# A change to a kernel

A Trainium2 kernel in raw Bass. Each change is traced through the code before it is run; then its result is given, and at the end why.

## The inputs

From the reference program:

~~~python
kernel_name = 'mk_seq_postln_d1_jaxref_r8_d9f477'
~~~

The reference program's inputs, by name, type and shape:

~~~text
L0_attn_u: float32 [4, 1024, 256]
L0_attn_W_in: float32 [1288, 256]
L0_attn_conv_w: float32 [768, 1, 4]
L0_attn_conv_b: float32 [768]
L0_attn_dt_bias: float32 [8]
L0_attn_A_log: float32 [8]
L0_attn_D: float32 [8]
L0_attn_norm_w: float32 [512]
L0_attn_W_out: float32 [256, 512]
L0_ffn_gate_w: float32 [16, 256]
L0_ffn_sgate_w: float32 [1, 256]
L0_ffn_w13: float32 [16, 352, 256]
L0_ffn_w2: float32 [16, 256, 176]
L0_ffn_shared_gate_up_w: float32 [1408, 256]
L0_ffn_shared_down_w: float32 [256, 704]
~~~

## The kernel

This version passes the check below. Parts that the changes do not touch are left out, as marked.

~~~python
from contextlib import ExitStack
import concourse.bass as bass
from concourse import mybir
F32 = mybir.dt.float32
F32R = mybir.dt.float32r
I32 = mybir.dt.int32
U32 = mybir.dt.uint32
ALU = mybir.AluOpType
ACT = mybir.ActivationFunctionType
AX = mybir.AxisListType
P = 128
DM = 256
KD = DM // P
DI = 512
KI = DI // P
NS = 128
NH = 8
HD = DI // NH
CONV = DI + 2 * NS
NG = CONV // P
# ... lines 21 to 33 stand in the diff
NSL = 704 // FI
REGION = NC * P + P
TILES = NC * TOPK + NE
RING = 8
YROW = DM + 2 * TOPK
# ... lines 39 to 44 left out
def met(count):
    return START + count
def primed(count):
    return 16 + count
def prime(pool, kept, sems):
    for j, s in enumerate(sems):
        pool.dma_start(kept.spare[j:j + 1, :], kept.padrow[0:1, 0:1]).then_inc(s, 16)
def start(nc, sems):
    with nc.Block() as block:
        @block.sync
        def _(sp):
            for s in sems:
                sp.sem_inc(s, START)
class Steps:
    def __init__(self, eng, sem, base=0):
        self.eng, self.sem, self.base, self.n = eng, sem, base, 0
    def done(self, ins, apart=False):
        self.n += 1
        ins.then_inc(self.sem, 1)
        self.eng.wait_ge(self.sem, self.base + self.n)
        if apart:
            waits_end(self.eng)
# ... lines 67 to 73 left out
def bc(ap, where, shape):
    return ap.unsqueeze(where).to_broadcast(shape)
def build(nc, uT, u, w_in, conv_w, conv_b, dt_bias, a_log, d_skip, norm_w, w_out, gate, up, down, out):
    with ExitStack() as whole:
        def keep(name, shape, dt=F32):
            return whole.enter_context(nc.sbuf_tensor(name, shape, dt))
        kept = Kept(
# ... lines 81 to 91 left out
            banks=[whole.enter_context(nc.psum_tensor(f"bank{i}", [P, 512], F32)) for i in range(8)],
# ... lines 93 to 96 left out
def mamba(nc, kept, uT, u, w_in, conv_w, conv_b, dt_bias, a_log, d_skip, norm_w, w_out, gate, up, down):
    ident, ones, half, place = kept.ident, kept.ones, kept.half, kept.place
    PA, PX, PG, PD, PY, PO = kept.banks[0:2], kept.banks[2], kept.banks[3], kept.banks[4:6], kept.banks[6], kept.banks[7]
    with ExitStack() as ctx:
        def sb(name, shape, dt=F32):
            return ctx.enter_context(nc.sbuf_tensor(name, shape, dt))
        looped = []
        def sem(name):
            looped.append(once(name))
# ... lines 106 to 115 stand in the diff
        dtb = sb("dtb", [P, NH])
        ah = sb("ah", [P, NH])
        dsk = sb("dsk", [P, NH])
# ... lines 119 to 137 stand in the diff
        xs = sb("xs", [P, DI])
        xD = sb("xD", [P, DI])
# ... lines 140 to 146 stand in the diff
        state = sb("state", [P, DI])
        ss = sb("ss", [P, 1])
        msq = sb("msq", [P, 1])
        rms = sb("rms", [P, 1])
        res = sb("res", [P, DM])
        bst = sb("bst", [P, 6])
        mv = sb("mv", [P, 2])
        vare = sb("vare", [P, 1])
# ... lines 155 to 161 stand in the diff
        topi = sb("topi", [P, 8], U32)
        chf = sb("chf", [P, TOPK])
# ... lines 164 to 176 left out
        gs = sb("gs", [P, 2, FI])
        hb = sb("hb", [P, 2, FI])
        hT = sb("hT", [HF, 2, 2, P])
# ... lines 180 to 185 stand in the diff
        acc_out = [sem("acc_out0"), sem("acc_out1")]
        padded = once("padded_end")
        pa_made = sem("pa_made")
# ... lines 189 to 194 left out
        dA_ready = sem("dA_ready")
# ... lines 196 to 203 left out
        dAw_ready = sem("dAw_ready")
        diff_made = sem("diff_made")
# ... lines 206 to 209 left out
        z_made = sem("z_made")
# ... lines 211 to 216 left out
        yg_ready = sem("yg_ready")
# ... lines 218 to 222 left out
        res_ready = sem("res_ready")
        var_ready = sem("var_ready")
# ... lines 225 to 231 stand in the diff
        mask_ready = sem("mask_ready")
        rank_made = sem("rank_made")
# ... lines 234 to 238 left out
        hT_ready = sem("hT_ready")
        dn_made = sem("dn_made")
# ... lines 241 to 250 stand in the diff
            return slice(c * w, c * w + w)
        def heads(ap):
            return ap.rearrange("p (h d) -> p h d", h=NH)
        def over(ap):
            return bc(ap, 2, [P, NH, HD])
        def uses(more):
# ... lines 257 to 271 left out
        def bank_of(key, more):
            return PA[plans[more].index(key) % 2]
        def wait_pa(pe, b, key, more):
# ... lines 275 to 285 left out
            turn(BATCH - 1, False)
        start(nc, looped)
# ... lines 288 to 298 stand in the diff
                    for c in range(CH + 1):
                        if c < CH:
                            sp.wait_ge(res_ready, met(b * CH + max(c - 1, 0)))
                            sp.dma_start(ut[:, c % 2], u[bass.ds(b * SEQ + c * P, P), :]).then_inc(u_in[c % 2], 16)
                        if more and c in (QB - 1, CH - 1):
                            k = c // QB
                            sp.wait_ge(z_made, met(b * CH + c + 1))
                            sp.dma_start(uTb[:, k], uT[:, :, bass.ds((b + 1) * SEQ + k * BLK, BLK)]).then_inc(uT_in[k], 16)
                        if c:
                            sp.wait_ge(acc_ready, met(b * CH + c))
# ... lines 309 to 311 left out
                sp.dma_start(kept.x_rows[NE * REGION:NE * REGION + P, :], kept.padrow[:]).then_inc(padded, 16)
                for j in range(2):
                    sp.wait_ge(acc_out[j], met(NC // 2 * 16))
                sp.wait_ge(padded, 16)
            @block.gpsimd
            def _(pool):
                pool.memset(ident[:], 0.0).then_inc(pool_own, 1)
                pool.memset(incl[:], 1.0).then_inc(pool_own, 1)
                pool.memset(later[:], 1.0).then_inc(pool_own, 1)
# ... lines 321 to 330 left out
                pool.memset(kept.padrow[:, DM + TOPK:DM + 2 * TOPK], -1.0).then_inc(consts, 1)
# ... lines 332 to 337 left out
                pool.affine_select(out=later[:], in_=later[:], compare_op=ALU.is_ge, fill=0.0, base=-1,
# ... lines 339 to 342 left out
                pool.wait_ge(loaded, 16 * LOADS)
                prime(pool, kept, scattered)
# ... lines 345 to 352 stand in the diff
                        if c < CH:
# ... lines 354 to 356 left out
                            pool.tensor_tensor(heads(xs[:]), heads(xtok[:, c % 2]), over(din[:, at(c, NH)]),
# ... lines 358 to 360 left out
                            else:
                                pool.wait_ge(yg_ready, met(b * CH))
# ... lines 363 to 366 left out
                        if 0 < c < CH:
                            pool.wait_ge(y1_ready, met(b * (CH - 1) + c))
                            pool.wait_ge(yg_ready, met(b * CH + c))
                            pool.tensor_tensor(y2[:], y1[:], xD[:], ALU.add).then_inc(y2_ready, 1)
# ... lines 371 to 385 left out
                    if more:
# ... lines 387 to 390 left out
            def _(pe):
# ... lines 392 to 408 stand in the diff
                    pe.wait_ge(dA_ready, met(b + 1))
                    for j, m in enumerate((incl, later, ones)):
                        mm = pe.matmul(PX[:, at(1 + j, CH * NH)], m[:], dA[:], start=True, stop=True)
                    mm.then_inc(sums_made, 1)
                def turn(b, more):
# ... lines 414 to 428 stand in the diff
                        pe.wait_ge(hT_ready, met(n))
                        for j in range(2):
                            mm = pe.transpose(PG[0:HF, DM + j * P:DM + (j + 1) * P], hb[:, s % 2, at(j, HF)], ident[:])
                        mm.then_inc(hT_made, 1)
                    def slice_down(c, s):
                        pe.wait_ge(hT_ready, met((b * CH + c) * NSL + s + 1))
                        if s == 0:
                            pe.wait_ge(acc_ready, met(b * CH + c))
                        for j in range(2):
                            mm = pe.matmul(PO[:, 0:DM], hT[:, s % 2, j], sdn[:, s, j],
                                           start=s == 0 and j == 0, stop=s == NSL - 1 and j == 1)
                        if s == NSL - 1:
                            mm.then_inc(dn_made, 1)
                    def rank(c):
                        pe.wait_ge(mask_ready, met(b * CH + c + 1))
                        pe.matmul(PY[:, RANK:RANK + NE], before[:], mask[:], start=True, stop=True)
                        pe.matmul(PY[:, TOT:TOT + NE], ones[:], mask[:], start=True, stop=True).then_inc(rank_made, 1)
                    for c in range(CH + 1):
                        n = b * CH + c
                        k, q = c // QB, c % QB
                        if c < CH:
                            pe.wait_ge(xc_ready, met((b * 2 + k + 1) * NG))
                            pe.wait_ge(ygT_ready, met(n))
                            pe.wait_ge(dec_ready, met(b + 1))
                            for j in range(KI):
                                mm = pe.transpose(PX[:, at(j)], xc[:, k, j, at(q)], ident[:])
                            mm.then_inc(xT_made, 1)
                            pe.wait_ge(hT_ready, met((b * CH + max(c - 1, 0)) * NSL))
                            pe.wait_ge(gm_ready, met(n))
# ... lines 458 to 470 stand in the diff
                            project_turn(0, NG - 1)
                        if c:
                            pe.wait_ge(x1_ready, met(n))
                            for d in range(KD):
                                mm = pe.transpose(PY[:, DM + d * P:DM + (d + 1) * P], x1[:, (c - 1) % 2, at(d)], ident[:])
                            mm.then_inc(x1T_made, 1)
                        if more and c == CH:
# ... lines 478 to 491 stand in the diff
                        if c < CH:
                            if c:
                                pe.wait_ge(E_ready, met(2 * n + 1))
                                pe.matmul(PD[0][:], xc[:, k, GC, at(q)], state[:], start=True, stop=True).then_inc(inter_made, 1)
                            pe.wait_ge(rank_read, met(n))
                            for h in range(NH):
                                if h % 4 == 0:
                                    pe.wait_ge(M_ready, met(2 * n + 1 + h // 4))
                                mm = pe.matmul(PY[:, at(h, HD)], M[:, h], xtok[:, c % 2, at(h, HD)],
                                               start=True, stop=True)
                            mm.then_inc(y_made, 1)
                            pe.wait_ge(xs_ready, met(n + 1))
                            pe.wait_ge(btok_ready, met(n + 1))
                            pe.matmul(PD[1][:], btok[:, c % 2], xs[:], start=True, stop=True).then_inc(st_made, 1)
# ... lines 506 to 513 left out
                        if c < CH:
                            pe.wait_ge(yg_ready, met(n + 1))
                            for j in range(KI):
                                mm = pe.transpose(PX[:, at(j)], yg[:, at(j)], ident[:])
                            mm.then_inc(ygT_made, 1)
# ... lines 519 to 521 left out
                        if c < CH:
                            pe.wait_ge(ygT_ready, met(n + 1))
                            for j in range(KI):
                                mm = pe.matmul(PY[:, 0:DM], ygT[:, at(j)], wout[:, j], start=j == 0, stop=j == KI - 1)
                            mm.then_inc(o_made, 1)
# ... lines 527 to 529 left out
                        if c < QB - 1:
                            project_turn(1, 2 * c)
                            project_turn(1, 2 * c + 1)
                        if more and QB <= c < CH:
                            project_turn(0, c - QB)
# ... lines 535 to 540 stand in the diff
                    project(PA[g % 2], 0, g)
                sum_decays(0)
                turns(pe, turn)
# ... lines 544 to 550 stand in the diff
                    if k == 0:
                        act.copy(raw[:, 1, g, 0:HALO], bank[:, BLK - HALO:BLK])
                    act.copy(raw[:, k, g, HALO:HALO + BLK], bank[:]).then_inc(raw_in, 1)
                def conv_silu(b, k, g):
                    act.wait_ge(conv_made, met((b * 2 + k) * NG + g + 1))
# ... lines 556 to 559 left out
                def decays(b):
                    act.wait_ge(sums_made, met(b + 1))
                    act.activation(dec[:].rearrange("p a n -> p (a n)"), PX[:, CH * NH:4 * CH * NH], ACT.Exp).then_inc(dec_ready, 1)
                def turn(b, more):
# ... lines 564 to 568 left out
                    def slice_silu(c, s):
                        act.wait_ge(pa_made, met(made(("up", c, s))))
                        act.wait_ge(h_ready, met(b * CH * NSL + max(c * NSL + s - 1, 0)))
                        act.activation(gs[:, s % 2], bank_of(("up", c, s), more)[:, 0:FI], ACT.Silu).then_inc(gs_ready, 1)
                    def slice_copy(c, s):
# ... lines 574 to 577 left out
                        act.copy(hT[:, s % 2].rearrange("p j t -> p (j t)"), PG[0:HF, DM:2 * DM]).then_inc(hT_ready, 1)
                    for c in range(CH + 1):
                        n = b * CH + c
                        if c < CH:
                            act.wait_ge(xT_made, met(n + 1))
                            act.wait_ge(y_made, met(b * CH + max(c - 1, 0)))
                            act.wait_ge(yg_ready, met(b * CH + max(c - 1, 0)))
                            act.copy(xtok[:, c % 2], PX[:]).then_inc(xtok_ready, 1)
# ... lines 586 to 588 left out
                            act.copy(btok[:, c % 2], PG[:, P:2 * P]).then_inc(btok_ready, 1)
                            act.wait_ge(M_ready, met(2 * n))
                            for j in range(2):
                                act.wait_ge(diff_made, met(2 * n + j + 1))
                                act.activation(E[:, 4 * j:4 * j + 4].rearrange("p h t -> p (h t)"), PD[j][:],
                                               ACT.Exp).then_inc(E_ready, 1)
                        if more and c == CH:
                            dt_exponent(b + 1)
                            raw_turn(0, NG - 2)
                            raw_turn(0, NG - 1)
# ... lines 599 to 605 stand in the diff
                            act.activation(ex[:], lg[:, 0:NE], ACT.Exp, bias=negm[:], accum_out=ez[:])
                            act.activation(e4[:], top[:, 0:TOPK], ACT.Exp, bias=negm[:])
                            act.activation(eg[:], lg[:, NE:NE + 1], ACT.Exp, scale=-1.0).then_inc(rex_ready, 1)
                        if c < CH:
# ... lines 610 to 615 stand in the diff
                            slice_copy(c - 1, 0)
                            slice_silu(c - 1, 2)
                            slice_copy(c - 1, 1)
                            slice_silu(c - 1, 3)
                        if c < CH:
                            act.wait_ge(ygT_made, met(n + 1))
                            act.wait_ge(o_made, met(n))
                            act.copy(ygT[:], PX[:]).then_inc(ygT_ready, 1)
                        if c:
                            slice_copy(c - 1, 2)
                        if c < CH:
                            act.wait_ge(yg_ready, met(n + 1))
                            act.wait_ge(rms_ready, met(n))
                            act.activation(ysq[:], yg[:], ACT.Square, accum_out=ss[:]).then_inc(ss_ready, 1)
# ... lines 630 to 634 left out
                        if more and c > QB:
                            conv_silu(b + 1, 0, c - QB - 1)
                        if c < QB - 1:
                            raw_turn(1, 2 * c)
                            raw_turn(1, 2 * c + 1)
                        if more and QB <= c < CH:
                            raw_turn(0, c - QB)
# ... lines 642 to 647 stand in the diff
                for g in range(NG):
                    conv_silu(0, 0, g)
                decays(0)
# ... lines 651 to 659 stand in the diff
                    w = dve.tensor_scalar(wout[:, j], wout[:, j], nw[:, j:j + 1], None, ALU.mult)
                w.then_inc(setup, 1)
# ... lines 662 to 664 left out
                for j in range(2):
                    w = dve.tensor_scalar(x1[:, j, YROW:ODD], tok_p[:], float(TOPK), float((j - 2) * P * TOPK), ALU.mult, ALU.add)
                w.then_inc(setup, 1)
                dve.wait_ge(setup, 5)
                def conv(own, b, k, g):
                    dve.wait_ge(raw_in, met((b * 2 + k) * NG + g + 1))
# ... lines 671 to 690 left out
                def softplus(own, b):
                    dve.wait_ge(dt_exp, met(b + 1))
                    own.done(dve.tensor_scalar(t0, e, 2.0, None, ALU.add))
# ... lines 694 to 696 left out
                    own.done(dve.tensor_scalar(pl, r2, 1.0 / 17, None, ALU.mult))
                    for odd in (15, 13, 11, 9, 7, 5, 3):
# ... lines 699 to 713 stand in the diff
                        own.done(dve.tensor_copy(lg[:], PY[:, 0:NE + 1]), apart=True)
                        own.done(dve.max(top[:], lg[:, 0:NE]))
# ... lines 716 to 718 left out
                        dve.tensor_copy(x1[:, c % 2, DM + TOPK:DM + 2 * TOPK], chf[:])
                        own.done(dve.tensor_tensor(oh[:], bc(kept.iota_e[:], 1, [P, TOPK, NE]),
                                                   bc(chf[:], 2, [P, TOPK, NE]), ALU.is_equal))
                        dve.tensor_reduce(mask[:], oh[:].rearrange("p k e -> p e k"), AX.X, ALU.add).then_inc(mask_ready, 1)
# ... lines 723 to 728 left out
                    def give_slots(c):
# ... lines 730 to 733 left out
                        dve.tensor_tensor(place[:], PY[:, TOT:TOT + NE], place[:], ALU.add).then_inc(rank_read, 1)
# ... lines 735 to 737 left out
                    def hidden(c, s):
                        n = (b * CH + c) * NSL + s
                        dve.wait_ge(gs_ready, met(n + 1))
                        dve.wait_ge(hT_made, met(b * CH * NSL + max(c * NSL + s - 1, 0)))
                        dve.tensor_tensor(hb[:, s % 2], gs[:, s % 2], bank_of(("up", c, s), more)[:, FI:2 * FI],
                                          ALU.mult).then_inc(h_ready, 1)
                    for c in range(CH + 1):
                        n = b * CH + c
                        if c < CH:
                            dve.wait_ge(g_made, met(n + 1))
                            dve.tensor_tensor(gm[:], PG[:, 0:P], incl[:], ALU.mult).then_inc(gm_ready, 1)
# ... lines 749 to 754 stand in the diff
                                                               ALU.mult, ALU.mult)
                                if h % 4 == 3:
                                    ins.then_inc(M_ready, 1)
# ... lines 758 to 763 stand in the diff
                            weigh(c - 1)
# ... lines 765 to 770 stand in the diff
                                              ALU.mult).then_inc(y1_ready, 1)
                        if c:
                            hidden(c - 1, 0)
                            hidden(c - 1, 1)
# ... lines 775 to 785 stand in the diff
                                dve.wait_ge(st_made, met(n + 1))
                                dve.tensor_tensor(state[:], PD[1][:], state[:], ALU.add).then_inc(state_ready, 1)
                            else:
                                dve.wait_ge(st_made, met(n + 1))
                                dve.tensor_copy(state[:], PD[1][:]).then_inc(state_ready, 1)
# ... lines 791 to 803 left out
                        if c < CH:
# ... lines 805 to 807 left out
                            dve.scalar_tensor_tensor(res[:], PY[:, 0:DM], rms[:], ut[:, c % 2], ALU.mult,
                                                     ALU.add).then_inc(res_ready, 1)
# ... lines 810 to 812 left out
                            dve.tensor_scalar(vare[:], mv[:, 1:2], EPS, None, ALU.add).then_inc(var_ready, 1)
# ... lines 814 to 817 left out
                            own.done(dve.tensor_scalar(x1[:, c % 2, YROW:ODD], x1[:, c % 2, YROW:ODD],
                                                       float(2 * P * TOPK), None, ALU.add))
                        if c:
                            dve.wait_ge(dn_made, met(n))
                            dve.wait_ge(x1_ready, met(n))
                            dve.wait_ge(acc_out[(c - 1) % 2], met((b * (CH // 2) + (c - 1) // 2) * 16))
                            dve.scalar_tensor_tensor(acc[:, (c - 1) % 2], PO[:, 0:DM], sg[:, 1:2], x1[:, (c - 1) % 2, 0:DM],
# ... lines 825 to 837 stand in the diff
def experts(nc, kept, up, down):
    pX, pU, pH, pO = (kept.banks[2 * j:2 * j + 2] for j in range(4))
    with ExitStack() as ctx:
        def sb(name, shape, dt=F32):
            return ctx.enter_context(nc.sbuf_tensor(name, shape, dt))
        def sem(name):
            return ctx.enter_context(nc.semaphore(name))
        UP, DOWN = KD * 2 * FI, 2 * DM
        STAGE = 3
        W = UP + DOWN
        we = sb("we", [P, 2, NE * W], F32R)
        raw = sb("raw_e", [P, STAGE, W])
# ... lines 850 to 908 left out
        with nc.Block() as block:
            @block.sync
            def _(sp):
                for e in range(NE):
                    if e >= STAGE:
                        sp.wait_ge(lo13_ready, e - STAGE + 1)
                        sp.wait_ge(lo2_ready, e - STAGE + 1)
                    sp.dma_start(raw[:, e % STAGE, 0:UP], up[:, e].rearrange("p k n -> p (k n)")).then_inc(raw_in[e % STAGE], 16)
# ... lines 917 to 930 left out
            def _(pool):
# ... lines 932 to 937 left out
                for e in range(NE):
                    pool.wait_ge(raw_in[e % STAGE], (e // STAGE + 1) * 32)
                    pool.wait_ge(hi2_ready, e + 1)
                    hi, lo, whole = split2(e)
# ... lines 942 to 952 left out
            def _(pe):
# ... lines 954 to 958 left out
                def product(out, x, rows, at_col, width, lo_ready, t):
                    def term(j, a, b, **flags):
                        return pe.matmul(out, x[:, a, j * P:(j + 1) * P], we[0:rows, b, bass.ds(at_col + j * width, width)], **flags)
                    for j in range(2):
                        term(j, 0, 0, start=j == 0, stop=False)
                        term(j, 0, 1, start=False, stop=False)
                    pe.wait_ge(lo_ready, t + 1)
                    term(0, 1, 0, start=False, stop=False)
                    return term(1, 1, 0, start=False, stop=True)
                def turn_rows(t, k, turn):
                    pe.wait_ge(x_in[k], turn * 16 + 16)
                    for d in range(KD):
                        mm = pe.transpose(pX[k % 2][:, d * P:(d + 1) * P], xr[:, k, d * P:(d + 1) * P], kept.ident[:])
# ... lines 972 to 975 left out
                def turn_hidden(t, k):
                    pe.wait_ge(h_ready, t + 1)
                    for j in range(2):
                        mm = pe.transpose(pH[k % 2][0:HF, j * P:(j + 1) * P], hb[:, k % 2, j * HF:(j + 1) * HF], kept.ident[:])
# ... lines 980 to 986 left out
                at = {}
# ... lines 988 to 995 left out
                def steps(turn, last):
                    at = {0: columns_of(RING * turn)}
# ... lines 998 to 1013 left out
                at = steps(TILES // RING - 1, True)
# ... lines 1015 to 1018 left out
            def _(act):
# ... lines 1020 to 1027 left out
                def gate(t, k):
# ... lines 1029 to 1063 left out
            def _(dve):
# ... lines 1065 to 1067 left out
                def lo_weights(experts_of):
                    for e in experts_of:
                        dve.wait_ge(raw_in[e % STAGE], (e // STAGE + 1) * 32)
                        dve.wait_ge(hi13_ready, e + 1)
                        hi, lo, whole = split13(e)
# ... lines 1073 to 1135 left out
def combine(nc, kept, out):
    TB = 4
    NB = NC // TB
    with ExitStack() as ctx:
        def sb(name, shape, dt=F32):
            return ctx.enter_context(nc.sbuf_tensor(name, shape, dt))
        def sem(name):
            return ctx.enter_context(nc.semaphore(name))
# ... lines 1144 to 1167 left out
        with nc.Block() as block:
            @block.sync
            def _(sp):
                for i in range(NB):
# ... lines 1172 to 1175 left out
                    sp.dma_start(xb[:, i % IN], block_rows(kept.base, i, 1)).then_inc(xb_in[i % IN], 16)
                for j in range(2):
                    sp.wait_ge(written[j], NB // 2 * 16)
            @block.vector
            def _(dve):
                def add_four(i):
                    y = ys[:, i % IN]
                    dve.wait_ge(ys_in[i % IN], (i // IN + 1) * 16)
                    dve.tensor_tensor(y[:, :, 0:2], y[:, :, 0:2], y[:, :, 2:4], ALU.add).then_inc(pairs_ready, 1)
                    dve.wait_ge(pairs_ready, i + 1)
                    dve.tensor_tensor(y[:, :, 0], y[:, :, 0], y[:, :, 1], ALU.add).then_inc(four_ready, 1)
                def stats(i):
# ... lines 1188 to 1196 left out
                    dve.tensor_scalar(vare[:, i % 2], mv[:, i % 2, :, 1], EPS, None, ALU.add).then_inc(var_ready, 1)
# ... lines 1198 to 1211 left out
            def _(pool):
                for i in range(NB):
# ... lines 1214 to 1217 left out
                    pool.tensor_tensor(sm[:, i % 2], ys[:, i % IN, :, 0], xb[:, i % IN], ALU.add).then_inc(sum_ready, 1)
# ... lines 1219 to 1233 left out
def kernel(**inputs):
# ... lines 1235 to 1238 left out
    def halves(w, p):
        return w.T.reshape(w.shape[1] // p, p, w.shape[0]).transpose(1, 0, 2)
# ... lines 1241 to 1246 left out
    laid = {
        "uT": halves(u, P),
        "u": u,
        "w_in": halves(a["L0_attn_W_in"], P),
        "conv_w": a["L0_attn_conv_w"].reshape(NG, P, TAPS).transpose(1, 0, 2),
        "conv_b": a["L0_attn_conv_b"].reshape(NG, P).T,
        "dt_bias": np.broadcast_to(a["L0_attn_dt_bias"], (P, NH)),
        "a_log": np.broadcast_to(a["L0_attn_A_log"], (P, NH)),
# ... lines 1255 to 1261 stand in the diff
    nc = bacc.Bacc("TRN2", target_bir_lowering=False, num_devices=1)
    arrays = {f"in_{k}": np.ascontiguousarray(v) for k, v in laid.items()}
    args = [nc.dram_tensor(k, v.shape, F32, kind="ExternalInput").ap() for k, v in arrays.items()]
    out = nc.dram_tensor("out_dram", (tokens, DM), F32, kind="ExternalOutput").ap()
# ... lines 1266 to 1268 left out
~~~

## The check

Each version is built for the chip and then run in the instruction-level simulator with its race detector on. The run must end, and the outputs must be finite and agree with the reference within bounds. A version can fail by a data race, a semaphore race, a deadlock, NaN or inf, wrong values, a read of memory that it has not written, or a refusal by the build. The simulator fills memory that was never written with NaN and refuses most reads of bytes that still belong to an earlier tile.

## Change 1, to the kernel above

~~~diff
--- before.py
+++ after.py
@@ -21,13 +21,15 @@
 GB, GC = KI, KI + 1
 TAPS = 4
 HALO = TAPS - 1
-PROJ = 2 * DI + 2 * NS + NH
+WIDE = 2 * DI + 2 * NS
+PROJ = WIDE + NH
 BATCH, SEQ = 4, 1024
 CH = SEQ // P
 NC = BATCH * CH
 BLK = 512
 QB = BLK // P
 NE = 16
+GATES = NE + 2
 TOPK = 4
 FI = 176
 HF = FI // 2
@@ -106,10 +108,12 @@
             return looped[-1]
         def once(name):
             return ctx.enter_context(nc.semaphore(name))
-        win = sb("win", [P, KD, PROJ])
+        win = sb("win", [P, 2, KD, WIDE], F32R)
+        wdt = sb("wdt", [P, KD, NH])
         wout = sb("wout", [P, KI, DM])
-        gw = sb("gw", [P, KD, NE + 1])
-        sup = sb("sup", [P, NSL, KD, 2 * FI])
+        gw = sb("gw", [P, 2, KD, GATES], F32R)
+        graw = sb("graw", [P, KD, GATES])
+        sup = sb("sup", [P, 2, NSL, KD, 2 * FI], F32R)
         sdn = sb("sdn", [HF, NSL, 2, DM])
         cw = sb("cw", [P, NG, TAPS])
         cb = sb("cb", [P, NG])
@@ -119,19 +123,22 @@
         nw = sb("nw", [P, KI])
         incl = sb("incl", [P, P])
         later = sb("later", [P, P])
+        laterr = sb("laterr", [P, P], F32R)
         before = sb("before", [P, P])
         uTb = sb("uTb", [P, 2, KD, BLK])
+        us = sb("us", [P, 2, 2, KD, BLK], F32R)
         ut = sb("ut", [P, 2, DM])
         raw = sb("raw", [P, 2, NG, HALO + BLK])
         xc = sb("xc", [P, 2, NG, BLK])
         dtw = sb("dtw", [P, 8, CH * NH])
         dts = sb("dts", [P, CH * NH])
         dA = sb("dA", [P, CH * NH])
+        dAs = sb("dAs", [P, 2, CH * NH], F32R)
         dec = sb("dec", [P, 3, CH * NH])
         din = sb("din", [P, CH * NH])
         xtok = sb("xtok", [P, 2, DI])
         btok = sb("btok", [P, 2, NS])
-        dAw = sb("dAw", [P, NH, P])
+        dAw = sb("dAw", [P, 2, NH, P], F32R)
         gm = sb("gm", [P, P])
         E = sb("E", [P, NH, P])
         M = sb("M", [P, NH, P])
@@ -140,7 +147,6 @@
         zs = sb("zs", [P, DI])
         y1 = sb("y1", [P, DI])
         y2 = sb("y2", [P, DI])
-        y3 = sb("y3", [P, DI])
         yg = sb("yg", [P, DI])
         ysq = sb("ysq", [P, DI])
         ygT = sb("ygT", [P, DI])
@@ -155,7 +161,7 @@
         rstd = sb("rstd", [P, 1])
         x1 = sb("x1", [P, 2, XW])
         acc = sb("acc", [P, 2, DM])
-        x1T = sb("x1T", [P, 2, KD, P])
+        x1T = sb("x1T", [P, 2, 2, KD, P], F32R)
         tok_p = sb("tok_p", [P, 1])
         lg = sb("lg", [P, NE + 1])
         top = sb("top", [P, 8])
@@ -180,6 +186,8 @@
         loaded = once("loaded")
         consts = once("consts")
         setup = once("setup")
+        whi_ready = once("whi_ready")
+        wlo_ready = once("wlo_ready")
         uT_in = [sem("uT_in0"), sem("uT_in1")]
         u_in = [sem("u_in0"), sem("u_in1")]
         scattered = [once("scattered0"), once("scattered1")]
@@ -225,7 +233,10 @@
         std_ready = sem("std_ready")
         x1_ready = sem("x1_ready")
         x1T_made = sem("x1T_made")
-        x1T_ready = sem("x1T_ready")
+        x1hi_ready = sem("x1hi_ready")
+        x1lo_ready = sem("x1lo_ready")
+        uhi_ready = sem("uhi_ready")
+        ulo_ready = sem("ulo_ready")
         lg_made = sem("lg_made")
         lg_ready = sem("lg_ready")
         rex_ready = sem("rex_ready")
@@ -241,10 +252,15 @@
         acc_ready = sem("acc_ready")
         dve_own = once("dve_own")
         pool_own = once("pool_own")
+        stage = raw[:].rearrange("p a g n -> p (a g n)")
+        win_raw = stage[:, 0:KD * PROJ]
+        sup_raw = stage[:, KD * PROJ:KD * PROJ + NSL * KD * 2 * FI]
+        parted = ((win, win_raw.rearrange("p (k n) -> p k n", k=KD)[:, :, 0:WIDE]),
+                  (sup, sup_raw.rearrange("p (s k n) -> p s k n", s=NSL, k=KD)), (gw, graw[:]))
         LOADS = 14
         CONSTS = 11
-        DVE_BASE = 1 + 15 + NG * (TAPS - 1)
-        DVE_TURN = 15 + 2 * NG * (TAPS - 1) + CH * (11 + 3) + CH + CH - 1
+        DVE_BASE = 2 + 17 + NG * (TAPS - 1)
+        DVE_TURN = 17 + 2 * NG * (TAPS - 1) + CH * (11 + 3) + CH + CH - 1
         POOL_BASE = 5
         POOL_TURN = CH + CH - 1
         def at(c, w=P):
@@ -288,11 +304,13 @@
         with nc.Block() as block:
             @block.sync
             def _(sp):
-                for t, src in ((win, w_in), (cw, conv_w), (cb, conv_b), (dtb, dt_bias), (ah, a_log),
-                               (dsk, d_skip), (nw, norm_w), (wout, w_out), (gw, gate), (sdn, down[:, NE:])):
+                sp.dma_start(win_raw, w_in.rearrange("p k n -> p (k n)")).then_inc(loaded, 16)
+                for t, src in ((cw, conv_w), (cb, conv_b), (dtb, dt_bias), (ah, a_log),
+                               (dsk, d_skip), (nw, norm_w), (wout, w_out), (graw, gate), (sdn, down[:, NE:])):
                     sp.dma_start(t[:], src).then_inc(loaded, 16)
                 for s in range(NSL):
-                    sp.dma_start(sup[:, s], up[:, NE + s]).then_inc(loaded, 16)
+                    n = KD * 2 * FI
+                    sp.dma_start(sup_raw[:, s * n:(s + 1) * n], up[:, NE + s].rearrange("p k n -> p (k n)")).then_inc(loaded, 16)
                 for k in range(2):
                     sp.dma_start(uTb[:, k], uT[:, :, k * BLK:(k + 1) * BLK]).then_inc(uT_in[k], 16)
                 def turn(b, more):
@@ -345,8 +363,9 @@
                 def spread(b, c):
                     pool.wait_ge(dA_ready, met(b + 1))
                     pool.wait_ge(diff_made, met((b * CH + c) * 2))
-                    pool.tensor_tensor(dAw[:], bc(incl[:], 1, [P, NH, P]),
-                                       bc(dA[:, at(c, NH)], 2, [P, NH, P]), ALU.mult).then_inc(dAw_ready, 1)
+                    for part in range(2):
+                        pool.tensor_tensor(dAw[:, part], bc(incl[:], 1, [P, NH, P]),
+                                           bc(dAs[:, part, at(c, NH)], 2, [P, NH, P]), ALU.mult).then_inc(dAw_ready, 1)
                 def turn(b, more):
                     own = Steps(pool, pool_own, POOL_BASE + b * POOL_TURN)
                     for c in range(CH + 1):
@@ -392,17 +411,24 @@
                 pe.wait_ge(consts, CONSTS)
                 pe.wait_ge(loaded, 16 * LOADS)
                 pe.wait_ge(setup, 5)
+                pe.wait_ge(wlo_ready, len(parted) + 1)
+                def product(out, left, right):
+                    for d in range(KD):
+                        for a in range(2):
+                            pe.matmul(out, left(0, d), right(a, d), start=d == 0 and a == 0, stop=False)
+                    for d in range(KD):
+                        mm = pe.matmul(out, left(1, d), right(0, d), start=False, stop=d == KD - 1)
+                    return mm
                 def project(bank, k, g):
-                    for d in range(KD):
-                        mm = pe.matmul(bank[:], win[:, d, at(NG - 2 + g)], uTb[:, k, d, :], start=d == 0, stop=d == KD - 1)
-                    mm.then_inc(pa_made, 1)
+                    product(bank[:], lambda a, d: win[:, a, d, at(NG - 2 + g)],
+                            lambda a, d: us[:, k, a, d, :]).then_inc(pa_made, 1)
                 def project_dt(b):
                     pe.wait_ge(uT_in[0], met(b * 16 + 16))
                     pe.wait_ge(uT_in[1], met(b * 16 + 16))
                     pe.wait_ge(ygT_ready, met(b * CH))
                     for c in range(CH):
                         for d in range(KD):
-                            mm = pe.matmul(PX[:, at(c, NH)], uTb[:, c // QB, d, at(c % QB)], win[:, d, PROJ - NH:PROJ],
+                            mm = pe.matmul(PX[:, at(c, NH)], uTb[:, c // QB, d, at(c % QB)], wdt[:, d],
                                            start=d == 0, stop=d == KD - 1)
                     mm.then_inc(dt_proj, 1)
                 def sum_decays(b):
@@ -414,15 +440,12 @@
                     def project_turn(k, g):
                         key = ("raw", k, g)
                         wait_pa(pe, b, key, more)
-                        if k == 0:
-                            pe.wait_ge(uT_in[0], met(b * 16 + 32))
+                        pe.wait_ge(ulo_ready, met(b * 2 + (2 if k else 3)))
                         project(bank_of(key, more), k, g)
                     def slice_up(c, s):
                         wait_pa(pe, b, ("up", c, s), more)
-                        for d in range(KD):
-                            mm = pe.matmul(bank_of(("up", c, s), more)[:, 0:2 * FI], x1T[:, c % 2, d], sup[:, s, d],
-                                           start=d == 0, stop=d == KD - 1)
-                        mm.then_inc(pa_made, 1)
+                        product(bank_of(("up", c, s), more)[:, 0:2 * FI], lambda a, d: x1T[:, c % 2, a, d],
+                                lambda a, d: sup[:, a, s, d]).then_inc(pa_made, 1)
                     def slice_turn(c, s):
                         n = (b * CH + c) * NSL + s
                         pe.wait_ge(h_ready, met(n + 1))
@@ -458,13 +481,15 @@
                             pe.transpose(PG[:, P:2 * P], xc[:, k, GB, at(q)], ident[:])
                             pe.matmul(PG[:, 0:P], xc[:, k, GB, at(q)], xc[:, k, GC, at(q)],
                                       start=True, stop=True).then_inc(g_made, 1)
-                            pe.wait_ge(dAw_ready, met(n + 1))
+                            pe.wait_ge(dAw_ready, met(2 * n + 2))
                             if c:
                                 pe.wait_ge(y1_ready, met(b * (CH - 1) + c - 1))
                             pe.wait_ge(state_ready, met(n))
                             for j in range(2):
-                                pe.matmul(PD[j][:], later[:], dAw[:, 4 * j:4 * j + 4],
-                                          start=True, stop=True).then_inc(diff_made, 1)
+                                for part in range(2):
+                                    mm = pe.matmul(PD[j][:], laterr[:], dAw[:, part, 4 * j:4 * j + 4],
+                                                   start=part == 0, stop=part == 1)
+                                mm.then_inc(diff_made, 1)
                         if more and c == CH:
                             project_dt(b + 1)
                             project_turn(0, NG - 2)
@@ -478,14 +503,13 @@
                             sum_decays(b + 1)
                         if c < CH:
                             pe.wait_ge(xtok_ready, met(n + 1))
-                            for d in range(KD):
-                                mm = pe.matmul(PX[:], uTb[:, k, d, at(q)], win[:, d, 0:DI], start=d == 0, stop=d == KD - 1)
-                            mm.then_inc(z_made, 1)
-                        if c:
-                            pe.wait_ge(x1T_ready, met(n))
-                            for d in range(KD):
-                                mm = pe.matmul(PY[:, 0:NE + 1], x1T[:, (c - 1) % 2, d], gw[:, d], start=d == 0, stop=d == KD - 1)
-                            mm.then_inc(lg_made, 1)
+                            pe.wait_ge(ulo_ready, met(b * 2 + k + 1))
+                            product(PX[:], lambda a, d: us[:, k, a, d, at(q)],
+                                    lambda a, d: win[:, a, d, 0:DI]).then_inc(z_made, 1)
+                        if c:
+                            pe.wait_ge(x1lo_ready, met(n))
+                            product(PY[:, 0:GATES], lambda a, d: x1T[:, (c - 1) % 2, a, d],
+                                    lambda a, d: gw[:, a, d]).then_inc(lg_made, 1)
                             slice_up(c - 1, 0)
                             slice_up(c - 1, 1)
                             rank(c - 1)
@@ -535,6 +559,7 @@
                         if c:
                             slice_down(c - 1, 3)
                 project_dt(0)
+                pe.wait_ge(ulo_ready, met(1))
                 for g in range(NG):
                     if g >= 2:
                         pe.wait_ge(raw_in, met(g - 1))
@@ -544,7 +569,13 @@
             @block.scalar
             def _(act):
                 act.wait_ge(loaded, 16 * LOADS)
+                for part, whole in parted:
+                    act.copy(part[:, 0], whole).then_inc(whi_ready, 1)
                 act.activation(E[:, 0, 0:NH], ah[:], ACT.Exp).then_inc(setup, 1)
+                act.wait_ge(dve_own, 2)
+                def u_hi(b, k):
+                    act.wait_ge(uT_in[k], met(b * 16 + 16))
+                    act.copy(us[:, k, 0], uTb[:, k]).then_inc(uhi_ready, 1)
                 def raw_copy(bank, b, k, g, made):
                     act.wait_ge(pa_made, met(made))
                     act.wait_ge(conv_made, met(b * 2 * NG + k * NG))
@@ -599,7 +630,7 @@
                         if c:
                             act.wait_ge(x1T_made, met(n))
                             act.wait_ge(dn_made, met(b * CH + max(c - 2, 0)))
-                            act.copy(x1T[:, (c - 1) % 2].rearrange("p k t -> p (k t)"), PY[:, DM:2 * DM]).then_inc(x1T_ready, 1)
+                            act.copy(x1T[:, (c - 1) % 2, 0].rearrange("p k t -> p (k t)"), PY[:, DM:2 * DM]).then_inc(x1hi_ready, 1)
                             if more and c == CH:
                                 decays(b + 1)
                             act.wait_ge(lg_ready, met(n))
@@ -610,6 +641,9 @@
                             act.wait_ge(z_made, met(n + 1))
                             act.wait_ge(yg_ready, met(n))
                             act.activation(zs[:], PX[:], ACT.Silu).then_inc(zs_ready, 1)
+                        if more and c in (QB, CH):
+                            act.wait_ge(z_made, met(b * CH + c))
+                            u_hi(b + 1, c // QB - 1)
                         if c:
                             slice_silu(c - 1, 0)
                             slice_silu(c - 1, 1)
@@ -642,6 +676,8 @@
                         if more and c == CH:
                             conv_silu(b + 1, 0, NG - 2)
                             conv_silu(b + 1, 0, NG - 1)
+                u_hi(0, 0)
+                u_hi(0, 1)
                 dt_exponent(0)
                 for g in range(NG):
                     raw_copy(PA[g % 2], 0, 0, g, g + 1)
@@ -651,9 +687,17 @@
                 turns(act, turn)
             @block.vector
             def _(dve):
-                dve.memset(raw[:, 0, :, 0:HALO], 0.0).then_inc(dve_own, 1)
                 dve.wait_ge(loaded, 16 * LOADS)
                 dve.wait_ge(consts, CONSTS)
+                for j, (part, whole) in enumerate(parted):
+                    dve.wait_ge(whi_ready, j + 1)
+                    dve.tensor_tensor(part[:, 1], whole, part[:, 0], ALU.subtract).then_inc(wlo_ready, 1)
+                dve.tensor_copy(laterr[:], later[:]).then_inc(wlo_ready, 1)
+                dve.tensor_copy(wdt[:], win_raw.rearrange("p (k n) -> p k n", k=KD)[:, :, WIDE:PROJ]).then_inc(dve_own, 1)
+                dve.wait_ge(dve_own, 1)
+                dve.wait_ge(wlo_ready, len(parted) + 1)
+                dve.memset(raw[:, 0, :, 0:HALO], 0.0).then_inc(dve_own, 1)
+                dve.wait_ge(dve_own, 2)
                 dve.wait_ge(setup, 1)
                 dve.tensor_scalar(ah[:], E[:, 0, 0:NH], -1.0, None, ALU.mult).then_inc(setup, 1)
                 for j in range(KI):
@@ -699,15 +743,24 @@
                         own.done(dve.scalar_tensor_tensor(pl, pl, 1.0 / odd, r2, ALU.add, ALU.mult))
                     own.done(dve.scalar_tensor_tensor(pl, pl, 1.0, r, ALU.add, ALU.mult))
                     own.done(dve.scalar_tensor_tensor(dts[:], pl, 2.0, m0, ALU.mult, ALU.add))
-                    dve.tensor_tensor(dA[:].rearrange("p (c h) -> p c h", c=CH),
-                                      dts[:].rearrange("p (c h) -> p c h", c=CH),
-                                      bc(ah[:], 1, [P, CH, NH]), ALU.mult).then_inc(dA_ready, 1)
+                    own.done(dve.tensor_tensor(dA[:].rearrange("p (c h) -> p c h", c=CH),
+                                               dts[:].rearrange("p (c h) -> p c h", c=CH),
+                                               bc(ah[:], 1, [P, CH, NH]), ALU.mult))
+                    own.done(dve.tensor_copy(dAs[:, 0], dA[:]))
+                    dve.tensor_tensor(dAs[:, 1], dA[:], dAs[:, 0], ALU.subtract).then_inc(dA_ready, 1)
+                def u_lo(b, k):
+                    dve.wait_ge(uhi_ready, met(b * 2 + k + 1))
+                    dve.tensor_tensor(us[:, k, 1], uTb[:, k], us[:, k, 0], ALU.subtract).then_inc(ulo_ready, 1)
                 def weigh_inputs(b):
                     dve.wait_ge(dec_ready, met(b + 1))
                     dve.wait_ge(xs_ready, met(b * CH))
                     dve.tensor_tensor(din[:], dec[:, 1], dts[:], ALU.mult).then_inc(din_ready, 1)
                 def turn(b, more):
                     own = Steps(dve, dve_own, DVE_BASE + b * DVE_TURN)
+                    def x1_lo(c):
+                        dve.wait_ge(x1hi_ready, met(b * CH + c + 1))
+                        dve.tensor_tensor(x1T[:, c % 2, 1].rearrange("p k t -> p (k t)"), PY[:, DM:2 * DM],
+                                          x1T[:, c % 2, 0].rearrange("p k t -> p (k t)"), ALU.subtract).then_inc(x1lo_ready, 1)
                     def route(c):
                         dve.wait_ge(lg_made, met(b * CH + c + 1))
                         dve.wait_ge(rex_ready, met(b * CH + c))
@@ -749,6 +802,8 @@
                             dve.wait_ge(gm_ready, met(n + 1))
                             dve.wait_ge(y_made, met(n))
                             for h in range(NH):
+                                if h == 4 and c:
+                                    x1_lo(c - 1)
                                 if h % 4 == 0:
                                     dve.wait_ge(E_ready, met(2 * n + 1 + h // 4))
                                 ins = dve.scalar_tensor_tensor(M[:, h], E[:, h], dts[:, c * NH + h:c * NH + h + 1], gm[:],
@@ -758,6 +813,9 @@
                         if more and c == CH:
                             dt_values(own, b + 1)
                             softplus(own, b + 1)
+                        if c == CH:
+                            x1_lo(c - 1)
+                        if more and c == CH:
                             conv(own, b + 1, 0, c - QB - 1)
                         if c:
                             route(c - 1)
@@ -765,6 +823,8 @@
                             give_slots(c - 1)
                         if more and c == CH:
                             weigh_inputs(b + 1)
+                        if more and c in (QB, CH):
+                            u_lo(b + 1, c // QB - 1)
                         if 0 < c < CH:
                             dve.wait_ge(inter_made, met(b * (CH - 1) + c))
                             dve.tensor_tensor(heads(y1[:]), heads(PD[0][:]), over(dec[:, 0, at(c, NH)]),
@@ -775,11 +835,11 @@
                         if c < CH:
                             dve.wait_ge(y_made, met(n + 1))
                             dve.wait_ge(y2_ready, met(n + 1))
-                            own.done(dve.tensor_tensor(y3[:], PY[:], y2[:], ALU.add))
+                            own.done(dve.tensor_tensor(y1[:], PY[:], y2[:], ALU.add))
                             dve.wait_ge(zs_ready, met(n + 1))
                             dve.wait_ge(ygT_made, met(n))
                             dve.wait_ge(ss_ready, met(n))
-                            dve.tensor_tensor(yg[:], y3[:], zs[:], ALU.mult).then_inc(yg_ready, 1)
+                            dve.tensor_tensor(yg[:], y1[:], zs[:], ALU.mult).then_inc(yg_ready, 1)
                             if c:
                                 dve.wait_ge(state_ready, met(n))
                                 own.done(dve.tensor_tensor(heads(state[:]), heads(state[:]), over(dec[:, 2, at(c, NH)]), ALU.mult))
@@ -825,13 +885,15 @@
                                                      ALU.mult, ALU.add).then_inc(acc_ready, 1)
                     if more:
                         assert own.n == DVE_TURN, own.n
-                front = Steps(dve, dve_own, 1)
+                front = Steps(dve, dve_own, 2)
+                u_lo(0, 0)
+                u_lo(0, 1)
                 dt_values(front, 0)
                 softplus(front, 0)
                 for g in range(NG):
                     conv(front, 0, 0, g)
                 weigh_inputs(0)
-                assert 1 + front.n == DVE_BASE, front.n
+                assert 2 + front.n == DVE_BASE, front.n
                 turns(dve, turn)
                 dve.wait_ge(scattered[0], primed(NC // 2 * TOPK * 16))
                 dve.wait_ge(scattered[1], primed(NC // 2 * TOPK * 16))
@@ -1255,7 +1317,7 @@
         "d_skip": np.broadcast_to(a["L0_attn_D"], (P, NH)),
         "norm_w": a["L0_attn_norm_w"].reshape(KI, P).T,
         "w_out": halves(a["L0_attn_W_out"], P),
-        "gate": halves(np.concatenate([a["L0_ffn_gate_w"], a["L0_ffn_sgate_w"]]), P),
+        "gate": halves(np.concatenate([a["L0_ffn_gate_w"], a["L0_ffn_sgate_w"], np.zeros((GATES - NE - 1, DM), np.float32)]), P),
         "up": np.stack([halves(w, P) for w in ups], axis=1),
         "down": np.stack([halves(w, HF) for w in downs], axis=1),
     }
~~~

### Trace

1. The hunks, in order.
   - Constants: WIDE=1280, PROJ=1288, GATES=18.
   - Tiles: `win`, `gw`, `sup` become F32R hi/lo pairs; `wdt` and `graw` are new.
   - Tiles: `laterr`, `us`, `dAs` are new, `dAw` and `x1T` doubled, `y3` removed.
   - Semaphores: `whi_ready`, `wlo_ready`, `x1hi_ready`, `x1lo_ready`, `uhi_ready`, `ulo_ready` in; `x1T_ready` out.
   - Views `win_raw`, `sup_raw` over `raw`; DVE_BASE and DVE_TURN changed.
   - SP loads into the views; Pool `spread` writes two parts; PE uses `product` (banks PA, PX, PY) and two-part PD products.
   - ACT: weight hi parts, `u_hi`, x1T hi. DVE: lo parts, `wdt`, a later memset, `dAs`, `u_lo`, `x1_lo`, y1 for y3.
   - Host gate gains one zero row.

2. Staging and space. `raw` has 2*6*515 = 6180 elements per partition; the views take 2576 + 4*2*352 = 2816, so 5392, which fits. LOADS: win, nine others, four sup slices = 14. Printed mamba tiles come to about 193 KB, with `us` 16384, `sup` 22528, `win` 20480, `raw` 24720 and `xc` 24576 the largest. The unprinted ones are not summed here; the Trainium skill gives about 208 KiB usable, so no shortage is shown.

3. Can `raw` be overwritten before the weights are read? ACT reads the views in three copies, each `.then_inc(whi_ready, 1)`. DVE waits for 1, 2, 3, subtracts, copies `wdt`, then has `dve.wait_ge(dve_own, 1)` and `dve.wait_ge(wlo_ready, len(parted) + 1)` = 4. Only then does it memset the halo, bringing `dve_own` to 2. ACT waits for `dve_own` 2 before any `raw_copy`. Closed. There is no cycle: the hi copies precede the ACT wait.

4. Who tells PE that `wdt` is written? PE waits on `wlo_ready` 4 and `setup` 5, not `dve_own`. The DVE increments of `setup` come after its wait on `dve_own` 1, and ACT's single `setup` increment cannot supply 5. So `setup` 5 covers `wdt`. `laterr` is the fourth `wlo_ready` increment, and its source is guarded by `consts`.

5. DVE step counts. `softplus` gains two `own.done` calls: dA, and `dAs[:, 0]`. 15 becomes 17 in both constants. The base moves 1 to 2 for the `wdt` copy plus memset, and `front = Steps(dve, dve_own, 2)` agrees with the assert. y3 to y1 keeps its `own.done`; `x1_lo` and `u_lo` use none.

6. `dAs` and `dAw`. `dAs[:, 1]` reads dA and part 0 after both are waited; `dA_ready` follows, so Pool and PE see all three. Overwrite at c=8: the last Pool read of `dAs` is chunk 7's spread. DVE has passed `E_ready` for chunk 7, which follows `diff_made`, which follows PE's `dAw_ready` met(2n+2). Two increments per chunk: n=0 needs 2, n=7 needs 16, n=31 needs 64. Pool rewrites `dAw` after `diff_made` met(2n), both halves of the previous chunk. Each PD group starts at part 0, stops at part 1, and increments once, so ACT's 2n+j+1 is unchanged. Operands are F32R on both sides, and Pool touches only SBUF.

7. `us`, hi part. Front: counts 1 and 2 of `uhi_ready`. Turn b, c=4: ACT waits `z_made` met(8b+4) and `uT_in[0]` met((b+1)*16+16). Readers of `us[:, 0]` are the projections of an earlier stretch, z of chunks 0 to 3, and DVE's `u_lo`, whose `ulo_ready` PE waited for before those products; PE matmuls finish in program order by the Trainium skill's TensorE page, so `z_made` 8b+4 covers them. At c=8, 8b+8 covers z of chunks 4 to 7 and `project_turn(1, ...)` from c<3. Closed for both halves.

8. `us`, lo part and waits. `ulo_ready`: front gives 1, 2; turn b gives 2b+3 and 2b+4. z waits 2b+k+1: b=0 gives 1 and 2; b=3 gives 7 and 8. `project_turn(0, ...)` waits 2b+3, the c=4 value; k=1 waits 2b+2. The front projection waits 1. All match.

9. Is `uTb` overwritten while hi or lo still reads it? SP loads half 0 at c=3 after `z_made` 8b+4, half 1 at c=7 after 8b+8. Those z products waited `ulo_ready` for the same half, which followed `uhi_ready`. `project_dt` lies earlier on PE. Closed by `pe.wait_ge(ulo_ready, met(b * 2 + k + 1))`.

10. Does a cycle form at c=4? ACT `u_hi` needs chunk 3's z and a DMA, and sits after zs. DVE `u_lo` sits after route and weigh; route needs logits, which PE issues after z. PE's z for chunk 4 needs `ulo_ready` 2b+2, from the turn before. No loop. At c=8 `u_lo` follows `weigh_inputs`, whose `dec_ready` comes from ACT's decays, before `u_hi`. No loop.

11. `x1_lo` now makes DVE read PSUM bank PY. PE writes PY[:, 256:512], increments `x1T_made`; ACT copies it, increments `x1hi_ready`; DVE reads after that. Could PE write PY meanwhile? After the transposes PE writes z into PX, then `pe.wait_ge(x1lo_ready, met(n))` precedes the logits in PY. No overlap between ACT and DVE, or DVE and PE. The instruction takes one PSUM input, which the PSUM page allows.

12. `x1_lo` at `h == 4 and c` stalls the second half of M. Its source needs `x1_ready` of c-1 (earlier in DVE order), PE transposes, and ACT's copy after both E halves; E waits only `M_ready` met(2n). PE reaches the transposes without the current M. No cycle. At c=8 it follows softplus, whose `dt_exp` ACT gives before the x1T copy. Counts: c=1..7 plus c=8 make eight per turn, matching met(n).

13. `x1T` slot reuse: at c ACT overwrites slot (c-1)%2 after `dn_made` 8b+c-2, meaning chunk c-3 is finished, including its up products. The lo write follows the hi write, so it inherits that order.

14. y1 reuse. At c>0 Pool reads y1 into y2; DVE waits `y2_ready` met(n+1) before overwriting y1 with PY+y2, and `own.done` guards the read into `yg`. The next y1 write follows the res chain: `o_made` needs `ygT`, which needs `yg_ready`. Closed.

15. Logits: 18 columns in PY, 17 copied to `lg`; the last is a zero weight. The locations of RANK and TOT are left out, but `rank` waits `mask_ready`, which follows the copy of `lg`. Is accuracy lost? hi*hi + hi*lo + lo*hi keeps all but the lo*lo term, and dt stays F32. Each `product` starts once and stops at its last of six matmuls.

16. Weighing: no fault appears. The riskiest new access is the DVE read of PY in `x1_lo`, beside ACT's read and PE's logits; `x1hi_ready` and `pe.wait_ge(x1lo_ready, met(n))` close it. The residual risk is in unprinted lines and operand rules for F32R. The forecast is a pass.

Verdict before the run: it passes the check (chance of passing: 80 in 100).

### Result

The version passed the check.

## Why change 1 passed

A near version failed with a data race:

~~~text
PsumBankConflict: PSUM bank conflict (core 0): PE WRITE(bank6) and the earlier DVE READ(bank6) both use PSUM bank 6, partitions 0-31, and nothing orders them: the earlier instruction is DVE instruction #87 and engine PE is only synchronized with DVE instructions through #82.
Prior Instruction I-5049 : DVE TensorTensor wait:S[x1hi_ready]>=R[DVE_tmp_4959] out=[dt.float32r@x1T_set+256:[[1024, 128], [1, 256]]] in=[dt.float32@bank6_set+256:[[512, 128], [1, 256]], dt.float32r@x1T_set:[[1024, 128], [1, 256]]] op=AluOpType.subtract  update:S[x1lo_ready]++1
[cut]
~~~

From that version to this one:

~~~diff
--- before.py
+++ after.py
@@ -413,10 +413,8 @@
                 pe.wait_ge(setup, 5)
                 pe.wait_ge(wlo_ready, len(parted) + 1)
-                def product(out, left, right, lo_ready=None):
+                def product(out, left, right):
                     for d in range(KD):
                         for a in range(2):
                             pe.matmul(out, left(0, d), right(a, d), start=d == 0 and a == 0, stop=False)
-                    if lo_ready is not None:
-                        pe.wait_ge(*lo_ready)
                     for d in range(KD):
                         mm = pe.matmul(out, left(1, d), right(0, d), start=False, stop=d == KD - 1)
@@ -510,7 +508,7 @@
                                     lambda a, d: win[:, a, d, 0:DI]).then_inc(z_made, 1)
                         if c:
-                            pe.wait_ge(x1hi_ready, met(n))
-                            product(PY[:, 0:GATES], lambda a, d: x1T[:, (c - 1) % 2, a, d], lambda a, d: gw[:, a, d],
-                                    (x1lo_ready, met(n))).then_inc(lg_made, 1)
+                            pe.wait_ge(x1lo_ready, met(n))
+                            product(PY[:, 0:GATES], lambda a, d: x1T[:, (c - 1) % 2, a, d],
+                                    lambda a, d: gw[:, a, d]).then_inc(lg_made, 1)
                             slice_up(c - 1, 0)
                             slice_up(c - 1, 1)
@@ -813,9 +811,10 @@
                                 if h % 4 == 3:
                                     ins.then_inc(M_ready, 1)
+                        if more and c == CH:
+                            dt_values(own, b + 1)
+                            softplus(own, b + 1)
                         if c == CH:
                             x1_lo(c - 1)
                         if more and c == CH:
-                            dt_values(own, b + 1)
-                            softplus(own, b + 1)
                             conv(own, b + 1, 0, c - QB - 1)
                         if c:
~~~

It could most easily have broken at PSUM bank 6, which is `PY`. `x1_lo` adds a DVE read of `PY[:, DM:2 * DM]`, and PE's next write to that bank is the logits product into `PY[:, 0:GATES]`. The columns differ but the bank and quadrants are the same. The hazard stands in the Trainium skill's PSUM page (a TensorE write and a VectorE read on one bank × quadrant at the same time collide even at disjoint columns), and the message reports that nothing orders the two.

The line that holds is `pe.wait_ge(x1lo_ready, met(n))` before the first logits matmul. `x1lo_ready` rises when the DVE subtract completes.

The near version waited on `x1hi_ready` there and placed the `x1lo_ready` wait inside `product`, after the four matmuls that use the left hi part. `x1hi_ready` proves that ACT's copy is done, not that the DVE subtract is. The message names the DVE subtract reading `bank6_set+256` and updating `x1lo_ready`, with PE synchronized with DVE only through #82, not #87. The PE instruction is cut; it is likely the first logits matmul. The third hunk moves `x1_lo` behind `dt_values` and `softplus` at c = 8, since ahead of them DVE would wait for `x1hi_ready`, which ACT gives there only after waiting for the `dt_abs` of `dt_values`; it adds no wait between PE and that read. By that page the two accesses collide on trn2 if they overlap in time; that was not run.

The trace in hindsight. The forecast was right. Step 11 decided it: it saw that `x1_lo` makes DVE read `PY`, asked whether PE could write the bank meanwhile, and closed it with the wait that the near version had put too late. No step that the forecast rests on was found false. Two details are: step 3 has ACT read the views in three copies, but only two read `win_raw` and `sup_raw` and the third reads `graw`; and in step 12 E waits for `diff_made` as well as `M_ready`, which adds no need for the current M. Step 2's total is partial and not all printed: the printed widths add up to about 191 KB without `x1`, whose `XW` is left out, and several tiles are not shown; step 12's "earlier in DVE order" rests on the left-out increment of `x1_ready`, and step 15 leaves RANK and TOT unseen. For the check, the pass settles the doubts about space, F32R operands and accuracy.

To carry over. When a change makes a second engine read a PSUM bank, check that the next TensorE write to any columns of that bank and quadrant waits for that reader's own completion, not for the earlier reader's.
